# A change to a kernel

A Trainium2 kernel in raw Bass. Each change is traced through the code before it is run; then its result is given, and at the end why.

## The inputs

From the reference program:

~~~python
kernel_name = 'mk_adj_resnorm_d2_adj_r2_de5e19'
_drawn_inputs = setup_inputs
def setup_inputs(seed: int=0):
    np.random.seed(seed)
    _w = jnp.asarray
    def _rec_inputs():
        import jax
        import jax.numpy as jnp
        _gk = jax.random.key(seed)
        x = -9.806e-05 + 1 * jax.random.normal(jax.random.fold_in(_gk, 1), (2048, 64), jnp.float32)
        _a = jax.random.bernoulli(jax.random.fold_in(_gk, 2), 0.000976562, (2048, 2048))
        _af = _a.astype(jnp.float32)
        adj = _af
        return (x, adj)
    x, adj = _rec_inputs()
    def _L0_gnn_setup():
        import jax, jax.numpy as jnp
        import numpy as np
        N, D_IN, D_OUT = (4096, 64, 64)
        MAX_NEIGH = 100
        DECAY = 0.5
        key = jax.random.key(seed)
        k1, k2, k3, k4 = jax.random.split(key, 4)
        stdv = 1.0 / np.sqrt(D_OUT)
        inputs = {'input': jax.random.normal(k1, (N, D_IN), dtype=jnp.float32), 'adj': jax.random.randint(k2, (N, N), 0, 2).astype(jnp.float32), 'weight': jax.random.uniform(k3, (D_IN, D_OUT), minval=-stdv, maxval=stdv, dtype=jnp.float32), 'bias': jax.random.uniform(k4, (D_OUT,), minval=-stdv, maxval=stdv, dtype=jnp.float32)}
        return inputs
    _L0_gnn_all = _L0_gnn_setup()
    _L0_gnn_in = {k: v for k, v in _L0_gnn_all.items() if k in ('weight', 'bias')}
    del _L0_gnn_all
    def _L1_gnn_setup():
        import jax, jax.numpy as jnp
        import numpy as np
        N, D_IN, D_OUT = (8192, 64, 64)
        AVG_DEG = 32.0
        L2_EPS = 1e-12
        key = jax.random.key(seed)
        kx, ka, kw, kb = jax.random.split(key, 4)
        X = jax.random.normal(kx, (N, D_IN), dtype=jnp.float32)
        adj = (jax.random.uniform(ka, (N, N)) < AVG_DEG / N).astype(jnp.float32)
        bound = 1.0 / np.sqrt(2 * D_IN)
        W = jax.random.uniform(kw, (2 * D_IN, D_OUT), dtype=jnp.float32, minval=-bound, maxval=bound)
        b = jax.random.uniform(kb, (D_OUT,), dtype=jnp.float32, minval=-bound, maxval=bound)
        return {'X': X, 'adj': adj, 'W': W, 'b': b}
    _L1_gnn_all = _L1_gnn_setup()
    _L1_gnn_in = {k: v for k, v in _L1_gnn_all.items() if k in ('W', 'b')}
    del _L1_gnn_all
    return {'x': x, 'adj': adj, 'L0_gnn_weight': _L0_gnn_in['weight'], 'L0_gnn_bias': _L0_gnn_in['bias'], 'L1_gnn_W': _L1_gnn_in['W'], 'L1_gnn_b': _L1_gnn_in['b']}
def setup_inputs(seed=0):
    import zlib
    import numpy as np
    out = dict(_drawn_inputs(seed))
    spreads = {}
    factors = {'L1_gnn_b': 3.942}
    for name, (base, spread) in spreads.items():
        noise = np.random.default_rng([zlib.crc32(name.encode()), seed]).standard_normal(out[name].shape)
        drawn = base * np.exp(spread * noise) if base else spread * noise
        out[name] = jnp.asarray(drawn.astype(out[name].dtype))
    for name, factor in factors.items():
        out[name] = (out[name] * factor).astype(out[name].dtype)
    return out
~~~

## The kernel

This version passes the check below. Parts that the changes do not touch are left out, as marked.

~~~python
from contextlib import ExitStack
import concourse.bass as bass
from concourse import mybir
P = 128
N, D = 2048, 64
NB = N // P
PARTS = 3
PD = PARTS * D
CH = 512
RT = CH // P
Q = N // CH
QB = 4
RING = 7
TURNED = 6
PARAMS_AT = 5
GATES = (7, 8, 9)
FLIGHT = 2
WRING = 4
LAG = 3
BEHIND = 3
LEAD = 2
STEPS = 2 * NB
TICKS = STEPS + BEHIND
ORDER = (0, 1, 2, 3, 5, 4) + tuple(range(6, TICKS))
ENDS = (NB - 1 + LAG + LEAD, NB - 1 + LAG + LEAD + BEHIND + 1)
PT = NB // 2
XT0 = 7
SUP0 = 8
TS = 256
NEIGH = 100
EXP1 = 128
LN_EPS = 1e-5
SS_MIN = 1e-24
SUP_SCALE = 2.0 ** (127 - NEIGH)
BATCHES = ((0, 4), (4, 8), (8, 12), (12, 14), (14, 16))
LAST = (4,)
STORES = (0, 1, 2, 4, 3)
ALU = mybir.AluOpType
ACT = mybir.ActivationFunctionType
AX_X = mybir.AxisListType.X
# ... lines 41 to 43 left out
def build(nc, x, adj, w0, b0, w1, b1, out):
    with ExitStack() as ctx:
        def sb(name, shape, dt):
            return ctx.enter_context(nc.sbuf_tensor(name, shape, dt))
        def psum(name, shape, dt):
            return ctx.enter_context(nc.psum_tensor(name, shape, dt))
        def sem(name):
            return ctx.enter_context(nc.semaphore(name))
        stage = sb("stage", [P, RING, RT, QB * P], F32)
        adjT = sb("adjT", [P, Q, QB, RT, QB, P], BF16)
        nat = sb("nat", [P, TURNED, RT, QB * P], BF16)
# ... lines 55 to 57 left out
        left32 = sb("left32", [P, NB, D], F32)
        sup = sb("sup", [P, NB, PD], BF16)
# ... lines 60 to 73 left out
        xT = t1[:, :, :].rearrange("p (k t) d -> p k (t d)", t=2)
# ... lines 75 to 85 left out
        acc = psum("acc", [P, 2 * RT, TS], F32)
# ... lines 87 to 91 left out
        w0_loaded = sem("w0_loaded")
# ... lines 93 to 97 left out
        ident32_ready = sem("ident32_ready")
# ... lines 99 to 101 left out
        xT_done = sem("xT_done")
        xT_ready = sem("xT_ready")
        sup_done = sem("sup_done")
        sup_hi = sem("sup_hi")
        sup_left = sem("sup_left")
        sup_mid = sem("sup_mid")
        sup_ready = sem("sup_ready")
# ... lines 109 to 116 left out
        x1_ready = sem("x1_ready")
        y_hi = sem("y_hi")
        y_left = sem("y_left")
        y_mid = sem("y_mid")
        y_ready = sem("y_ready")
        diag_ready = sem("diag_ready")
        nat_loaded = [sem(f"nat_loaded{k}") for k in range(TURNED)]
        turned = [sem(f"turned{k}") for k in range(TURNED)]
        agg_done = sem("agg_done")
        chain = sem("chain")
        power_set = sem("power_set")
        degree_ready = [sem(f"degree_ready{k}") for k in range(len(BATCHES))]
        weighted = [sem(f"weighted{k}") for k in range(len(BATCHES))]
# ... lines 130 to 139 left out
        stored = sem("stored")
        def group_at(m):
            k, c = (m // 2, 0) if m % 2 == 0 else ((m - BEHIND) // 2, 1)
            return (2 * (k // (NB // 2)) + c, NB // 2 - 1 - k % (NB // 2)) if 0 <= k < NB else None
        units = sorted(((4 * j + BEHIND * c, 2 * (j // QB) + c, QB - 1 - j % QB) for j in range(2 * QB) for c in range(2)))
        units = [(q, k) for _, q, k in units]
        early_units, by_dma = units[:len(units) - TURNED], units[len(units) - TURNED:]
        def wait_adj(eng, u):
            eng.wait_ge(adj_loaded[u % RING], 16 * (u // RING + 1) - (16 if u % RING == 0 else 0))
        def turned_by_dma(m):
            q, bp = group_at(m)
            return (q, bp // 2) in by_dma
        fills = []
# ... lines 153 to 162 left out
            if group_at(m) and not turned_by_dma(m):
                fills.append(("adj", *group_at(m)))
        fills += [("x1T", 2), ("yu", 2), ("x1T", 3), ("yu", 3)]
        number = {f: i for i, f in enumerate(fills)}
        def step(q, b):
            return (q // 2) * NB + NB - 1 - b
        def batch(k):
            return slice(*BATCHES[k])
        def size(k):
            return BATCHES[k][1] - BATCHES[k][0]
        def rows(q):
            return slice(q * RT, q * RT + RT)
        x_v = x.rearrange("(t p) d -> p t d", p=P)
        out_v = out.rearrange("(t p) d -> p t d", p=P)
        adj_v = adj.rearrange("(c r p) (q n) -> c q p r n", r=RT, p=P, n=QB * P)
        block = ctx.enter_context(nc.Block())
        @block.sync
        def _(sp):
            def load_x(h):
                sp.dma_start(xs[:, h * PT:(h + 1) * PT, :], x_v[:, h * PT:(h + 1) * PT, :]).then_inc(x_loaded[h], 16)
            for r in range(RT):
                sp.dma_start(stage[:, 0, r, :], adj_v[0, QB - 1][:, r, :]).then_inc(adj_first[r], 16)
            load_x(1)
            for u in range(1, len(early_units)):
                q, k = early_units[u]
                if u == 3:
                    load_x(0)
                if u == PARAMS_AT:
                    sp.wait_ge(wd_zeroed, 2)
                    sp.dma_start(b0row[:, :], b0.partition_broadcast(P)).then_inc(par_loaded, 16)
                    sp.dma_start(b1row[:, :], b1.partition_broadcast(P)).then_inc(par_loaded, 16)
                    for h in range(2):
                        sp.dma_start(wd1[h * D:(h + 1) * D, h, 0, :], w1[D:2 * D, :]).then_inc(par_loaded, 16)
                        sp.dma_start(wd1[h * D:(h + 1) * D, h, 1, :], w1[0:D, :]).then_inc(par_loaded, 16)
                if u >= RING:
                    oq, ok = early_units[u - RING]
                    sp.wait_ge(tmp_full, number[("adj", oq, 2 * ok)] + 1)
                sp.dma_start(stage[:, u % RING, :, :], adj_v[q, k]).then_inc(adj_loaded[u % RING], 16)
            for i, (q, k) in enumerate(by_dma):
                sp.wait_ge(nat_loaded[i], 16)
                sp.dma_start_transpose(out=adjT[:, q, k, :, :, :].rearrange("p r b n -> p (r b) n"),
                                       in_=nat[:, i, :, :].rearrange("p r n -> p (r n)")).then_inc(turned[i], 16)
            for k in STORES:
                sp.wait_ge(out_ready[k], size(k))
                sp.dma_start(out_v[:, batch(k), :], xs[:, batch(k), :]).then_inc(stored, 16)
            sp.wait_ge(stored, 16 * len(BATCHES))
        @block.gpsimd
        def _(pool):
            nc.gpsimd.memset(ident32[:], 0.0).then_inc(zeroed, 1)
            nc.gpsimd.memset(ident16[:], 0.0).then_inc(zeroed, 1)
            nc.gpsimd.memset(suffix[:], -float(EXP1)).then_inc(zeroed, 1)
            nc.gpsimd.memset(rest[:], -float(EXP1)).then_inc(zeroed, 1)
            def select(t, op, fill, s=1):
                return nc.gpsimd.affine_select(out=t[:, :], in_=t[:, :], compare_op=op, fill=fill, base=0,
                                               pattern=[[-s, P]], channel_multiplier=s)
            pool.wait_ge(zeroed, 4)
            select(ident16, ALU.not_equal, 1.0).then_inc(consts, 1)
            select(ident32, ALU.not_equal, 1.0).then_inc(ident32_ready, 1)
            pool.wait_ge(consts, 1)
            select(suffix, ALU.is_ge, 0.0).then_inc(consts, 1)
            select(rest, ALU.is_ge, 0.0, -1).then_inc(consts, 1)
            pool.wait_ge(consts, 3)
            select(suffix, ALU.not_equal, float(EXP1 * NEIGH)).then_inc(consts, 1)
            select(rest, ALU.not_equal, -float(EXP1 * (NEIGH + 1))).then_inc(consts, 1)
            nc.gpsimd.memset(power[:, :], -0.5).then_inc(power_set, 1)
            pool.wait_ge(power_set, 1)
            nc.gpsimd.memset(ysp[:, :, PD:PD + 2], 1.0).then_inc(consts, 1)
            for i, (q, k) in enumerate(by_dma):
                if i < len(GATES):
                    wait_adj(pool, GATES[i])
                else:
                    pool.wait_ge(nat_loaded[i - FLIGHT], 16)
                nc.gpsimd.dma_start(nat[:, i, :, :], adj_v[q, k]).then_inc(nat_loaded[i], 16)
            for q in range(Q):
                pool.wait_ge(cnt_done[q % 2], min(step(q, RT * q) + 2, (q // 2 + 1) * NB))
                for b in range(RT * q, RT * q + RT):
                    d = adjT[:, q, b // QB, b % RT, b % QB, :]
                    nc.gpsimd.tensor_tensor(d, d, ident16[:, :], ALU.add).then_inc(diag_ready, 1)
            def norm_power(k):
                pool.wait_ge(clamped[k], 1)
                nc.gpsimd.tensor_tensor(small[:, 3, batch(k)], square[:, batch(k)], power[:, 0:size(k)],
                                        ALU.pow).then_inc(norm_ready[k], 1)
            def spread_power(k):
                pool.wait_ge(spread_ready[k], size(k) // 2)
                nc.gpsimd.tensor_scalar(small[:, 0, batch(k)], stats[:, 0, batch(k), 2], 1.0 / D, LN_EPS, ALU.mult,
                                        ALU.add).then_inc(variance_ready[k], 1)
                pool.wait_ge(variance_ready[k], 1)
                nc.gpsimd.tensor_tensor(small[:, 1, batch(k)], small[:, 0, batch(k)], power[:, 0:size(k)],
                                        ALU.pow).then_inc(root_ready[k], 1)
# ... lines 252 to 260 left out
        def _(act):
            act.wait_ge(wd_zeroed, 2)
            for h in range(2):
                act.dma_start(wd0[h * D:(h + 1) * D, h, :], w0).then_inc(w0_loaded, 16)
            act.wait_ge(table_fed, 1)
            act.wait_ge(eps_set, 1)
            nc.scalar.activation(root[:, 0, 0:1], square[:, 0:1], ACT.Sqrt)
            def copy_xT():
                act.wait_ge(xT_done, 1)
                nc.scalar.copy(xT[:, 4:8, :], acc[:, 2:4, :].rearrange("p a (b n) -> p (a b) n", n=P)).then_inc(xT_ready, 1)
            def sup_high():
                act.wait_ge(sup_done, 1)
                nc.scalar.activation(sup[:, PT:NB, 0:D], acc[:, 6:8, :].rearrange("p a (b d) -> p (a b) d", d=D),
                                     ACT.Copy, scale=SUP_SCALE).then_inc(sup_hi, 1)
            def sup_middle():
                act.wait_ge(sup_left, 1)
                nc.scalar.copy(sup[:, PT:NB, D:2 * D], left32[:, PT:NB, :]).then_inc(sup_mid, 1)
            def spread_root0(q):
                act.wait_ge(measured, 2 * (q + 1))
                nc.scalar.activation(root[:, 0, rows(q)], stats[:, 0, rows(q), 2], ACT.Sqrt, bias=eps[:, 0:1],
                                     scale=4.0 / D).then_inc(rooted, 1)
            def weights(c, n):
                act.wait_ge(cnt_done[c], n + 1)
                if n >= WRING:
                    act.wait_ge(w_used[c], n - WRING + 1)
                nc.scalar.activation(wts[:, c, n % WRING, :].bitcast(I16), cnt[:, c, :], ACT.Relu).then_inc(w_ready[c], 1)
            def copy_x1T(q):
                n = number[("x1T", q)]
                act.wait_ge(tmp_full, n + 1)
                nc.scalar.copy(x1T[:, q % 2, :, :],
                               tmp[:, n % 2, 0:2 * P].rearrange("p (k n) -> p k n", k=2)).then_inc(tmp_read[n % 2], 1)
            def y_high(q):
                n = number[("yu", q)]
                act.wait_ge(tmp_full, n + 1)
                nc.scalar.copy(ysp[:, rows(q), 0:D],
                               tmp[:, n % 2, :].rearrange("p (t s d) -> p t s d", t=RT, s=2)[:, :, 0, :]).then_inc(y_hi, 1)
            def y_middle(q):
                act.wait_ge(y_left, q + 1)
                nc.scalar.copy(ysp[:, rows(q), D:2 * D], left32[:, rows(q), :]).then_inc(y_mid, 1)
            for tick in range(TICKS):
                if tick == BEHIND + 1:
                    weights(1, tick - BEHIND)
                if tick < STEPS:
                    weights(0, tick)
                if tick == 0:
                    copy_xT()
                if tick == 1:
                    sup_high()
                if tick == 2:
                    sup_middle()
                if tick == SUP0 - 1:
                    act.wait_ge(tmp_read[number[("sup", 0)] % 2], number[("sup", 0)] // 2 + 1)
                    nc.scalar.copy(sup[:, 0:PT, 0:D], sup32[:, :, :]).then_inc(sup_hi, 1)
                if tick == SUP0 + 1:
                    act.wait_ge(sup_left, 2)
                    nc.scalar.copy(sup[:, 0:PT, D:2 * D], left32[:, 0:PT, :]).then_inc(sup_mid, 1)
                for q in range(2):
                    if tick == ENDS[q] + 1:
                        spread_root0(q)
                    if tick == ENDS[q] + 3:
                        copy_x1T(q)
                    if tick == ENDS[q] + 4:
                        y_high(q)
                    if tick == ENDS[q] + 5:
                        y_middle(q)
                if tick >= BEHIND and tick != BEHIND + 1:
                    weights(1, tick - BEHIND)
            spread_root0(2)
            copy_x1T(2)
            spread_root0(3)
            y_high(2)
            y_middle(2)
# ... lines 333 to 335 left out
            def weigh_u(k):
                act.wait_ge(degree_ready[k], 1)
                for t in range(*BATCHES[k]):
                    nc.scalar.activation(u1[:, t, :], u1[:, t, :], ACT.Copy,
                                         scale=degree[:, t:t + 1]).then_inc(weighted[k], 1)
            def relu(k):
                act.wait_ge(z_ready[k], 1)
                nc.scalar.activation(t1[:, batch(k), :], t0[:, batch(k), :], ACT.Relu).then_inc(relued[k], 1)
            def shift_scale(k):
                act.wait_ge(shift_ready[k], 1)
                for t in range(*BATCHES[k]):
                    nc.scalar.activation(t2[:, t, :], t1[:, t, :], ACT.Identity, bias=small[:, 2, t:t + 1],
                                         scale=small[:, 3, t:t + 1]).then_inc(scaled[k], 1)
            def output(k):
                act.wait_ge(root_ready[k], 1)
                for t in range(*BATCHES[k]):
                    nc.scalar.activation(xs[:, t, :], t0[:, t, :], ACT.Copy,
                                         scale=small[:, 1, t:t + 1]).then_inc(out_ready[k], 1)
            def norm_root(k):
                act.wait_ge(clamped[k], 1)
                nc.scalar.activation(root[:, 1, batch(k)], square[:, batch(k)], ACT.Sqrt).then_inc(root_ready[k], 1)
            def spread_root(k):
                act.wait_ge(variance_ready[k], 1)
                nc.scalar.activation(root[:, 0, batch(k)], small[:, 0, batch(k)], ACT.Sqrt).then_inc(root_ready[k], 1)
# ... lines 360 to 377 left out
        def _(dve):
            steps = [0]
            def link(ins):
                steps[0] += 1
                ins.then_inc(chain, 1)
                dve.wait_ge(chain, steps[0])
            def tmp_bank(f):
                n = number[f]
                dve.wait_ge(tmp_full, n + 1)
                return tmp[:, n % 2, :]
            def spread(v):
                return v.unsqueeze(2).to_broadcast([P, v.shape[1], D])
            def measure(k, v, data):
                for t in range(v.start, v.stop, 2):
                    yield nc.vector.bn_stats(stats[:, k, t:t + 2, :].rearrange("p s c -> p (s c)"),
                                             data[:, t:t + 2, :].rearrange("p t d -> p d t"))
            def inverse_root(v):
                y, h = small[:, 0, v], small[:, 1, v]
                link(nc.vector.reciprocal(y, root[:, 0, v]))
                link(nc.vector.scalar_tensor_tensor(out=h, in0=y, scalar=-4.0 / D, in1=y, op0=ALU.mult, op1=ALU.mult))
                link(nc.vector.scalar_tensor_tensor(out=h, in0=stats[:, 0, v, 2], scalar=D * LN_EPS, in1=h,
                                                    op0=ALU.add, op1=ALU.mult))
                link(nc.vector.scalar_tensor_tensor(out=h, in0=h, scalar=3.0, in1=y, op0=ALU.add, op1=ALU.mult))
            def finish_layer0(q, part):
                v = rows(q)
                c = q % 2
                if part == 0:
                    dve.wait_ge(w_used[c], (q // 2 + 1) * NB)
                    sums = acc[:, c * RT:(c + 1) * RT, 0:PD].rearrange("p t (k d) -> p t d k", k=PARTS)
                    nc.vector.reduce_sum(t0[:, v, :], sums, AX_X).then_inc(acc_read, 1)
                if part == 1:
                    dve.wait_ge(acc_read, q + 1)
                    link(nc.vector.tensor_tensor(t0[:, v, :], t0[:, v, :], xs[:, v, :], ALU.add))
                if part == 2:
                    for stat in measure(0, v, t0):
                        stat.then_inc(measured, 1)
                if part == 3:
                    dve.wait_ge(measured, 2 * (q + 1))
                    link(nc.vector.scalar_tensor_tensor(out=t2[:, v, :], in0=spread(stats[:, 0, v, 1]), scalar=-1.0,
                                                        in1=t0[:, v, :], op0=ALU.mult, op1=ALU.add))
                if part == 4:
                    dve.wait_ge(rooted, q + 1)
                    inverse_root(v)
                    nc.vector.tensor_tensor(x1[:, v, :], t2[:, v, :], spread(small[:, 1, v]),
                                            ALU.mult).then_inc(x1_ready, 1)
                if part == 6:
                    bank = tmp_bank(("yu", q)).rearrange("p (t s d) -> p t s d", t=RT, s=2)
                    dve.wait_ge(y_hi, q + 1)
                    nc.vector.tensor_tensor(left32[:, v, :], bank[:, :, 0, :], ysp[:, v, 0:D],
                                            ALU.subtract).then_inc(y_left, 1)
                    nc.vector.tensor_tensor(u1[:, v, :], bank[:, :, 1, :],
                                            b1row[:, :].unsqueeze(1).to_broadcast([P, RT, D]),
                                            ALU.add).then_inc(tmp_read[number[("yu", q)] % 2], 1)
                if part == 7:
                    dve.wait_ge(y_mid, q + 1)
                    nc.vector.tensor_tensor(ysp[:, v, 2 * D:3 * D], left32[:, v, :], ysp[:, v, D:2 * D],
                                            ALU.subtract).then_inc(y_ready, 1)
            nc.vector.memset(square[:, 0:1], 1.0).then_inc(table_fed, 1)
            nc.vector.memset(eps[:, :], 4 * LN_EPS).then_inc(eps_set, 1)
            nc.vector.memset(wd0[:], 0.0).then_inc(wd_zeroed, 1)
            nc.vector.memset(wd1[:], 0.0).then_inc(wd_zeroed, 1)
            for m in ORDER:
                if m == BEHIND + 2:
                    dve.wait_ge(sup_hi, 1)
                    nc.vector.scalar_tensor_tensor(out=left32[:, PT:NB, :],
                                                   in0=acc[:, 6:8, :].rearrange("p a (b d) -> p (a b) d", d=D),
                                                   scalar=SUP_SCALE, in1=sup[:, PT:NB, 0:D],
                                                   op0=ALU.mult, op1=ALU.subtract).then_inc(sup_left, 1)
                if m == BEHIND + 1:
                    dve.wait_ge(sup_mid, 1)
                    nc.vector.tensor_tensor(sup[:, PT:NB, 2 * D:3 * D], left32[:, PT:NB, :], sup[:, PT:NB, D:2 * D],
                                            ALU.subtract).then_inc(sup_ready, 1)
                if m == XT0:
                    bank = tmp_bank(("xT", 0))
                    nc.vector.tensor_copy(xT[:, 0:4, :], bank.rearrange("p (k n) -> p k n", k=4)).then_inc(
                        tmp_read[number[("xT", 0)] % 2], 1)
                if m == SUP0:
                    bank = tmp_bank(("sup", 0))
                    nc.vector.tensor_scalar(sup32[:, :, :], bank.rearrange("p (t d) -> p t d", t=PT), SUP_SCALE,
                                            None, ALU.mult).then_inc(tmp_read[number[("sup", 0)] % 2], 1)
                if m == SUP0 + 2:
                    dve.wait_ge(sup_hi, 2)
                    nc.vector.tensor_tensor(left32[:, 0:PT, :], sup32[:, :, :], sup[:, 0:PT, 0:D],
                                            ALU.subtract).then_inc(sup_left, 1)
                if m == SUP0 + 4:
                    dve.wait_ge(sup_mid, 2)
                    nc.vector.tensor_tensor(sup[:, 0:PT, 2 * D:3 * D], left32[:, 0:PT, :], sup[:, 0:PT, D:2 * D],
                                            ALU.subtract).then_inc(sup_ready, 1)
                if m == ENDS[0] - 1:
                    dve.wait_ge(par_loaded, 16 * 6)
                    dve.wait_ge(x_loaded[0], 16)
                    dve.wait_ge(x_loaded[1], 16)
                    link(nc.vector.tensor_tensor(xs[:, :, :], xs[:, :, :],
                                                 b0row[:, :].unsqueeze(1).to_broadcast([P, NB, D]), ALU.add))
                for q in (0, 1):
                    if ENDS[q] <= m < ENDS[q] + 8:
                        finish_layer0(q, m - ENDS[q])
                if group_at(m) and not turned_by_dma(m):
                    q, bp = group_at(m)
                    bank = tmp_bank(("adj", q, bp))
                    nc.vector.tensor_copy(adjT[:, q, bp // 2, :, bp % 2 * 2:bp % 2 * 2 + 2, :],
                                          bank.bitcast(BF16).rearrange("p (r k n) -> p r k n", r=RT, k=2)).then_inc(
                        tmp_read[number[("adj", q, bp)] % 2], 1)
            for q, part in ((2, 0), (2, 1), (2, 2), (2, 3), (2, 4), (3, 0), (3, 1), (3, 2), (3, 3), (3, 4), (2, 6), (2, 7),
# ... lines 482 to 484 left out
            def done(ins, k, name):
                steps[0] += 1
                ins.then_inc(chain, 1)
                made[k, name] = steps[0]
            def need(k, name):
                dve.wait_ge(chain, made[k, name])
            def sums(k):
                g, r = BATCHES[k][0] // RT, BATCHES[k][0] % RT
                return agg[g][:, r:r + size(k), :]
            def own_spread(k):
                for t in range(BATCHES[k][0], BATCHES[k][1], 2):
                    done(nc.vector.bn_stats(stats[:, 2, t:t + 2, :].rearrange("p s c -> p (s c)"),
                                            x1[:, t:t + 2, :].rearrange("p t d -> p d t")), k, "own_stats")
                need(k, "own_stats")
                done(nc.vector.tensor_scalar(own[:, batch(k)], stats[:, 2, batch(k), 2], 1.0 / D, LN_EPS, ALU.mult,
                                             ALU.add), k, "own_spread")
            def clip(k):
                dve.wait_ge(agg_done, k + 1)
                nc.vector.tensor_scalar(degree[:, batch(k)], sums(k)[:, :, PD], 1.0, None, ALU.max).then_inc(degree_ready[k], 1)
            def total(k):
                dve.wait_ge(agg_done, k + 1)
                done(nc.vector.reduce_sum(t0[:, batch(k), :], sums(k)[:, :, 0:PD].rearrange("p t (k d) -> p t d k", k=PARTS),
                                          AX_X), k, "total")
            def limit(k):
                dve.wait_ge(degree_ready[k], 1)
                done(nc.vector.scalar_tensor_tensor(out=bound[:, batch(k)], in0=degree[:, batch(k)], scalar=SS_MIN,
                                                    in1=degree[:, batch(k)], op0=ALU.mult, op1=ALU.mult), k, "limit")
            def add_u(k):
                need(k, "total")
                dve.wait_ge(weighted[k], size(k))
                nc.vector.tensor_tensor(t0[:, batch(k), :], t0[:, batch(k), :], u1[:, batch(k), :],
                                        ALU.add).then_inc(z_ready[k], 1)
            def norm_stats(k):
                dve.wait_ge(relued[k], 1)
                for stat in measure(1, batch(k), t1):
                    done(stat, k, "norm_stats")
            def mean_square(k):
                need(k, "norm_stats")
                done(nc.vector.scalar_tensor_tensor(out=square[:, batch(k)], in0=stats[:, 1, batch(k), 1], scalar=float(D),
                                                    in1=stats[:, 1, batch(k), 1], op0=ALU.mult, op1=ALU.mult), k, "mean_square")
            def add_spread(k):
                need(k, "mean_square")
                done(nc.vector.tensor_tensor(square[:, batch(k)], square[:, batch(k)], stats[:, 1, batch(k), 2], ALU.add),
                     k, "add_spread")
            def clamp(k):
                need(k, "add_spread")
                need(k, "limit")
                nc.vector.tensor_tensor(square[:, batch(k)], square[:, batch(k)], bound[:, batch(k)],
                                        ALU.max).then_inc(clamped[k], 1)
            def shift_mean(k):
                need(k, "norm_stats")
                if k in LAST:
                    need(k, "norm_inverse")
                else:
                    dve.wait_ge(norm_ready[k], 1)
                nc.vector.scalar_tensor_tensor(out=small[:, 2, batch(k)], in0=stats[:, 1, batch(k), 1], scalar=-1.0,
                                               in1=small[:, 3, batch(k)], op0=ALU.mult, op1=ALU.mult).then_inc(shift_ready[k], 1)
            def centre(k):
                need(k, "norm_stats")
                done(nc.vector.scalar_tensor_tensor(out=t2[:, batch(k), :], in0=spread(stats[:, 1, batch(k), 1]), scalar=-1.0,
                                                    in1=t1[:, batch(k), :], op0=ALU.mult, op1=ALU.add), k, "centre")
            def scale(k):
                need(k, "centre")
                if k in LAST:
                    need(k, "norm_inverse")
                else:
                    dve.wait_ge(norm_ready[k], 1)
                nc.vector.tensor_tensor(t2[:, batch(k), :], t2[:, batch(k), :], spread(small[:, 3, batch(k)]),
                                        ALU.mult).then_inc(scaled[k], size(k))
            def add_x1(k):
                dve.wait_ge(scaled[k], size(k))
                done(nc.vector.tensor_tensor(t0[:, batch(k), :], t2[:, batch(k), :], x1[:, batch(k), :], ALU.add), k, "add_x1")
            def spread_stats(k):
                need(k, "add_x1")
                for stat in measure(0, batch(k), t0):
                    stat.then_inc(spread_ready[k], 1)
# ... lines 561 to 568 left out
            def product(k):
                dve.wait_ge(relued[k], 1)
                done(nc.vector.tensor_tensor(t3[:, 0:size(k), :], t1[:, batch(k), :], x1[:, batch(k), :], ALU.mult), k, "product")
            def covariance(k):
                need(k, "product")
                done(nc.vector.reduce_sum(small[:, 4, batch(k)], t3[:, 0:size(k), :], AX_X), k, "covariance")
            def norm_recip(k):
                dve.wait_ge(clamped[k], 1)
                done(nc.vector.reciprocal(small[:, 5, batch(k)], square[:, batch(k)]), k, "norm_recip")
            def share(k):
                need(k, "norm_recip")
                done(nc.vector.scalar_tensor_tensor(out=small[:, 6, batch(k)], in0=stats[:, 1, batch(k), 2], scalar=1.0 / D,
                                                    in1=small[:, 5, batch(k)], op0=ALU.mult, op1=ALU.mult), k, "share")
            def fixed(k):
                need(k, "share")
                need(k, "own_spread")
                done(nc.vector.tensor_tensor(small[:, 6, batch(k)], small[:, 6, batch(k)], own[:, batch(k)], ALU.add),
                     k, "fixed")
            def norm_first(k):
                dve.wait_ge(root_ready[k], 1)
                need(k, "norm_recip")
                done(nc.vector.tensor_tensor(small[:, 7, batch(k)], root[:, 1, batch(k)], small[:, 5, batch(k)], ALU.mult),
                     k, "norm_first")
            def norm_half(k):
                dve.wait_ge(root_ready[k], 1)
                done(nc.vector.scalar_tensor_tensor(out=small[:, 8, batch(k)], in0=root[:, 1, batch(k)], scalar=-0.5,
                                                    in1=root[:, 1, batch(k)], op0=ALU.mult, op1=ALU.mult), k, "norm_half")
            def norm_error(k):
                need(k, "norm_half")
                need(k, "norm_recip")
                done(nc.vector.tensor_tensor(small[:, 8, batch(k)], small[:, 8, batch(k)], small[:, 5, batch(k)], ALU.mult),
                     k, "norm_error")
            def norm_inverse(k):
                need(k, "norm_error")
                need(k, "norm_first")
                done(nc.vector.scalar_tensor_tensor(out=small[:, 3, batch(k)], in0=small[:, 8, batch(k)], scalar=1.5,
                                                    in1=small[:, 7, batch(k)], op0=ALU.add, op1=ALU.mult), k, "norm_inverse")
            def cross(k):
                need(k, "norm_inverse")
                need(k, "covariance")
                done(nc.vector.scalar_tensor_tensor(out=small[:, 4, batch(k)], in0=small[:, 4, batch(k)], scalar=2.0 / D,
                                                    in1=small[:, 3, batch(k)], op0=ALU.mult, op1=ALU.mult), k, "cross")
            def variance(k):
                need(k, "cross")
                need(k, "fixed")
                nc.vector.tensor_tensor(small[:, 0, batch(k)], small[:, 4, batch(k)], small[:, 6, batch(k)],
                                        ALU.add).then_inc(variance_ready[k], 1)
            def spread_recip(k):
                dve.wait_ge(variance_ready[k], 1)
                done(nc.vector.reciprocal(small[:, 9, batch(k)], small[:, 0, batch(k)]), k, "spread_recip")
            def spread_first(k):
                dve.wait_ge(root_ready[k], 2)
                need(k, "spread_recip")
                done(nc.vector.tensor_tensor(small[:, 10, batch(k)], root[:, 0, batch(k)], small[:, 9, batch(k)], ALU.mult),
                     k, "spread_first")
            def spread_half(k):
                dve.wait_ge(root_ready[k], 2)
                done(nc.vector.scalar_tensor_tensor(out=small[:, 11, batch(k)], in0=root[:, 0, batch(k)], scalar=-0.5,
                                                    in1=root[:, 0, batch(k)], op0=ALU.mult, op1=ALU.mult), k, "spread_half")
            def spread_error(k):
                need(k, "spread_half")
                need(k, "spread_recip")
                done(nc.vector.tensor_tensor(small[:, 11, batch(k)], small[:, 11, batch(k)], small[:, 9, batch(k)], ALU.mult),
                     k, "spread_error")
            def spread_inverse(k):
                need(k, "spread_error")
                need(k, "spread_first")
                done(nc.vector.scalar_tensor_tensor(out=small[:, 1, batch(k)], in0=small[:, 11, batch(k)], scalar=1.5,
                                                    in1=small[:, 10, batch(k)], op0=ALU.add, op1=ALU.mult), k, "spread_inverse")
# ... lines 638 to 715 left out
        def _(pe):
            def tmp_bank(f):
                n = number[f]
                if n >= 2:
                    pe.wait_ge(tmp_read[n % 2], n // 2)
                return tmp[:, n % 2, :]
            def read(f):
                n = number[f]
                pe.wait_ge(tmp_read[n % 2], n // 2 + 1)
            def transpose_adj(m):
                q, bp = group_at(m)
                u = units.index((q, bp // 2))
                wait_adj(pe, u)
                bank = tmp_bank(("adj", q, bp)).bitcast(BF16)
                halves = stage[:, u % RING, :, :].bitcast(BF16)
                for k in range(2):
                    for r in range(RT):
                        j0 = ((2 * bp + k) % QB) * P
                        last = nc.tensor.transpose(bank[:, (2 * r + k) * P:(2 * r + k + 1) * P],
                                                   halves[:, r, 2 * j0 + 1:2 * (j0 + P):2], ident16[:, :])
                last.then_inc(tmp_full, 1)
# ... lines 737 to 748 left out
            def where(c, n):
                return 2 * (n // NB) + c, NB - 1 - n % NB
            def block_of(q, b):
                return adjT[:, q, b // QB, :, b % QB, :]
            def count(c, n):
                q, b = where(c, n)
                if n >= 1:
                    pe.wait_ge(w_ready[c], n)
                if (q, b // QB) in by_dma:
                    pe.wait_ge(turned[by_dma.index((q, b // QB))], 16)
                else:
                    read(("adj", q, b // 2))
                if b < NB - 1:
                    nc.tensor.matmul(cnt[:, c, :], rest[:, :], block_of(q, b + 1), start=False, stop=False,
                                     skip_group_check=True)
                nc.tensor.matmul(cnt[:, c, :], suffix[:, :], block_of(q, b), start=(b == NB - 1), stop=True,
                                 skip_group_check=True).then_inc(cnt_done[c], 1)
            def weigh(c, n):
                q, b = where(c, n)
                pe.wait_ge(w_ready[c], n + 1)
                if q < 2 and b in (NB - 1, PT - 1):
                    pe.wait_ge(sup_ready, 1 if b >= PT else 2)
                if b == NB - 1 and q >= 2:
                    pe.wait_ge(acc_read, q - 1)
                for r in range(RT):
                    last = nc.tensor.matmul(acc[:, c * RT + r, 0:PD], wts[:, c, n % WRING, r * P:(r + 1) * P],
                                            sup[:, b, :], start=(b == NB - 1 and r % 2 == 0), stop=(b == 0),
                                            skip_group_check=True)
                last.then_inc(w_used[c], 1)
            def transpose_x1(q):
                bank = tmp_bank(("x1T", q))
                pe.wait_ge(x1_ready, q + 1)
                for k in range(2):
                    t = q * RT + 2 * k
                    last = nc.tensor.transpose(bank[:, k * P:(k + 1) * P],
                                               x1[:, t:t + 2, :].rearrange("p t d -> p (t d)"), ident32[:, :])
                last.then_inc(tmp_full, 1)
# ... lines 786 to 794 left out
            def aggregate(g, blocks, tiles=range(RT)):
# ... lines 796 to 803 left out
                return last
            def transpose_x(h, bank):
                pe.wait_ge(x_loaded[h], 16)
                for k in range(4):
                    t = h * PT + 2 * k
                    last = nc.tensor.transpose(bank(k), xs[:, t:t + 2, :].rearrange("p t d -> p (t d)"), ident32[:, :])
                return last
            def support(h, bank):
                for k in range(4):
                    last = nc.tensor.matmul(bank(k), xT[:, 4 * h + k, :], wd0[:, :, :].rearrange("p t d -> p (t d)"),
                                            start=True, stop=True)
                return last
            def quarter(bank):
                return lambda k: bank[:, k * P:(k + 1) * P]
            def acc_bank(t):
                return lambda k: acc[:, t + k // 2, (k % 2) * P:(k % 2 + 1) * P]
            pe.wait_ge(consts, 1)
            transpose_first()
            pe.wait_ge(consts, 6)
            early = range(0, PT)
            third = range(PT, PT + RT)
            fourth = range(PT + RT, NB)
            def turn_adj(m):
                if m < TICKS and group_at(m) and not turned_by_dma(m):
                    transpose_adj(m)
            for n in range(BEHIND):
                count(0, n)
                if n == 0:
                    pe.wait_ge(ident32_ready, 1)
                    transpose_x(1, acc_bank(2)).then_inc(xT_done, 1)
                if n == 1:
                    pe.wait_ge(w0_loaded, 32)
                    pe.wait_ge(xT_ready, 1)
                    support(1, acc_bank(6)).then_inc(sup_done, 1)
            turn_adj(BEHIND)
            count(0, BEHIND)
            count(1, 0)
            turn_adj(BEHIND + 2)
            count(1, 1)
            turn_adj(BEHIND + 1)
            weigh(0, 0)
            count(0, BEHIND + 1)
            weigh(0, 1)
            turn_adj(BEHIND + 3)
            for tick in range(BEHIND + 2, TICKS):
# ... lines 849 to 853 left out
                if m == XT0:
                    transpose_x(0, quarter(tmp_bank(("xT", 0)))).then_inc(tmp_full, 1)
                if m == SUP0:
                    bank = tmp_bank(("sup", 0))
# ... lines 858 to 902 left out
_INS = ['x', 'adj', 'L0_gnn_weight', 'L0_gnn_bias', 'L1_gnn_W', 'L1_gnn_b']
_OUTS = [((N, D), 'float32')]
def kernel(**inputs):
# ... lines 906 to 911 left out
    for name in _INS:
        a = _np.ascontiguousarray(inputs[name])
        arrays[f"in_{name}_dram"] = a
        args.append(nc.dram_tensor(f"in_{name}_dram", a.shape, _mybir.dt.from_np(a.dtype), kind="ExternalInput").ap())
    for i, (shape, dtype) in enumerate(_OUTS):
        dt = _mybir.dt.from_np(_np.dtype(dtype))
        args.append(nc.dram_tensor(f"out_{i}_dram", shape, dt, kind="ExternalOutput").ap())
# ... lines 919 to 922 left out
~~~

## The check

Each version is built for the chip and then run in the instruction-level simulator with its race detector on. The run must end, and the outputs must be finite and agree with the reference within bounds. A version can fail by a data race, a semaphore race, a deadlock, NaN or inf, wrong values, a read of memory that it has not written, or a refusal by the build. The simulator fills memory that was never written with NaN and refuses most reads of bytes that still belong to an earlier tile. The race detector takes semaphore waits and drains, with what follows from them, as order. Queue order serves between TensorE's matmuls and transposes, except in the row-tile case below; on another engine it does not order a compute instruction's write after an earlier compute instruction's read, whatever the distance. It also counts as data races, when nothing orders them, two engines on one PSUM bank and 32-partition quadrant, reads included; two matmuls from different row tiles of one tiling mode into one bank and quadrant; and two Pool instructions in which different Q7 cores both read or both write the same 16 partitions, the cores being counted from each operand's start partition. A wait on an engine's compute instruction covers its earlier compute instructions. Most reads of SBUF or PSUM bytes last written under another tensor's name are refused, padding included.

## Change 1, to the kernel above

~~~diff
--- before.py
+++ after.py
@@ -10,11 +10,10 @@
 RT = CH // P
 Q = N // CH
 QB = 4
-RING = 7
-TURNED = 6
+RING = 8
+TURNED = 4
 PARAMS_AT = 5
-GATES = (7, 8, 9)
-FLIGHT = 2
+PACKS = (19, 20, 21, 23)
 WRING = 4
 LAG = 3
 BEHIND = 3
@@ -120,7 +119,7 @@
         y_mid = sem("y_mid")
         y_ready = sem("y_ready")
         diag_ready = sem("diag_ready")
-        nat_loaded = [sem(f"nat_loaded{k}") for k in range(TURNED)]
+        nat_ready = sem("nat_ready")
         turned = [sem(f"turned{k}") for k in range(TURNED)]
         agg_done = sem("agg_done")
         chain = sem("chain")
@@ -143,7 +142,7 @@
             return (2 * (k // (NB // 2)) + c, NB // 2 - 1 - k % (NB // 2)) if 0 <= k < NB else None
         units = sorted(((4 * j + BEHIND * c, 2 * (j // QB) + c, QB - 1 - j % QB) for j in range(2 * QB) for c in range(2)))
         units = [(q, k) for _, q, k in units]
-        early_units, by_dma = units[:len(units) - TURNED], units[len(units) - TURNED:]
+        by_dma = units[len(units) - TURNED:]
         def wait_adj(eng, u):
             eng.wait_ge(adj_loaded[u % RING], 16 * (u // RING + 1) - (16 if u % RING == 0 else 0))
         def turned_by_dma(m):
@@ -166,6 +165,8 @@
         number = {f: i for i, f in enumerate(fills)}
         def step(q, b):
             return (q // 2) * NB + NB - 1 - b
+        def part(h):
+            return slice(NB - 4 * (h + 1), NB - 4 * h)
         def batch(k):
             return slice(*BATCHES[k])
         def size(k):
@@ -183,8 +184,8 @@
             for r in range(RT):
                 sp.dma_start(stage[:, 0, r, :], adj_v[0, QB - 1][:, r, :]).then_inc(adj_first[r], 16)
             load_x(1)
-            for u in range(1, len(early_units)):
-                q, k = early_units[u]
+            for u in range(1, len(units)):
+                q, k = units[u]
                 if u == 3:
                     load_x(0)
                 if u == PARAMS_AT:
@@ -195,11 +196,11 @@
                         sp.dma_start(wd1[h * D:(h + 1) * D, h, 0, :], w1[D:2 * D, :]).then_inc(par_loaded, 16)
                         sp.dma_start(wd1[h * D:(h + 1) * D, h, 1, :], w1[0:D, :]).then_inc(par_loaded, 16)
                 if u >= RING:
-                    oq, ok = early_units[u - RING]
+                    oq, ok = units[u - RING]
                     sp.wait_ge(tmp_full, number[("adj", oq, 2 * ok)] + 1)
                 sp.dma_start(stage[:, u % RING, :, :], adj_v[q, k]).then_inc(adj_loaded[u % RING], 16)
             for i, (q, k) in enumerate(by_dma):
-                sp.wait_ge(nat_loaded[i], 16)
+                sp.wait_ge(nat_ready, RT * (i + 1))
                 sp.dma_start_transpose(out=adjT[:, q, k, :, :, :].rearrange("p r b n -> p (r b) n"),
                                        in_=nat[:, i, :, :].rearrange("p r n -> p (r n)")).then_inc(turned[i], 16)
             for k in STORES:
@@ -227,12 +228,6 @@
             nc.gpsimd.memset(power[:, :], -0.5).then_inc(power_set, 1)
             pool.wait_ge(power_set, 1)
             nc.gpsimd.memset(ysp[:, :, PD:PD + 2], 1.0).then_inc(consts, 1)
-            for i, (q, k) in enumerate(by_dma):
-                if i < len(GATES):
-                    wait_adj(pool, GATES[i])
-                else:
-                    pool.wait_ge(nat_loaded[i - FLIGHT], 16)
-                nc.gpsimd.dma_start(nat[:, i, :, :], adj_v[q, k]).then_inc(nat_loaded[i], 16)
             for q in range(Q):
                 pool.wait_ge(cnt_done[q % 2], min(step(q, RT * q) + 2, (q // 2 + 1) * NB))
                 for b in range(RT * q, RT * q + RT):
@@ -265,16 +260,9 @@
             act.wait_ge(table_fed, 1)
             act.wait_ge(eps_set, 1)
             nc.scalar.activation(root[:, 0, 0:1], square[:, 0:1], ACT.Sqrt)
-            def copy_xT():
-                act.wait_ge(xT_done, 1)
-                nc.scalar.copy(xT[:, 4:8, :], acc[:, 2:4, :].rearrange("p a (b n) -> p (a b) n", n=P)).then_inc(xT_ready, 1)
-            def sup_high():
-                act.wait_ge(sup_done, 1)
-                nc.scalar.activation(sup[:, PT:NB, 0:D], acc[:, 6:8, :].rearrange("p a (b d) -> p (a b) d", d=D),
-                                     ACT.Copy, scale=SUP_SCALE).then_inc(sup_hi, 1)
-            def sup_middle():
-                act.wait_ge(sup_left, 1)
-                nc.scalar.copy(sup[:, PT:NB, D:2 * D], left32[:, PT:NB, :]).then_inc(sup_mid, 1)
+            def sup_middle(h):
+                act.wait_ge(sup_left, h + 1)
+                nc.scalar.copy(sup[:, part(h), D:2 * D], left32[:, part(h), :]).then_inc(sup_mid, 1)
             def spread_root0(q):
                 act.wait_ge(measured, 2 * (q + 1))
                 nc.scalar.activation(root[:, 0, rows(q)], stats[:, 0, rows(q), 2], ACT.Sqrt, bias=eps[:, 0:1],
@@ -300,19 +288,19 @@
             for tick in range(TICKS):
                 if tick == BEHIND + 1:
                     weights(1, tick - BEHIND)
+                if tick == BEHIND:
+                    weights(1, 0)
                 if tick < STEPS:
                     weights(0, tick)
-                if tick == 0:
-                    copy_xT()
-                if tick == 1:
-                    sup_high()
-                if tick == 2:
-                    sup_middle()
+                if tick == BEHIND - 1:
+                    sup_middle(0)
+                if tick == BEHIND:
+                    sup_middle(1)
                 if tick == SUP0 - 1:
                     act.wait_ge(tmp_read[number[("sup", 0)] % 2], number[("sup", 0)] // 2 + 1)
                     nc.scalar.copy(sup[:, 0:PT, 0:D], sup32[:, :, :]).then_inc(sup_hi, 1)
                 if tick == SUP0 + 1:
-                    act.wait_ge(sup_left, 2)
+                    act.wait_ge(sup_left, 3)
                     nc.scalar.copy(sup[:, 0:PT, D:2 * D], left32[:, 0:PT, :]).then_inc(sup_mid, 1)
                 for q in range(2):
                     if tick == ENDS[q] + 1:
@@ -323,7 +311,7 @@
                         y_high(q)
                     if tick == ENDS[q] + 5:
                         y_middle(q)
-                if tick >= BEHIND and tick != BEHIND + 1:
+                if tick > BEHIND + 1:
                     weights(1, tick - BEHIND)
             spread_root0(2)
             copy_x1T(2)
@@ -432,18 +420,23 @@
                     dve.wait_ge(y_mid, q + 1)
                     nc.vector.tensor_tensor(ysp[:, v, 2 * D:3 * D], left32[:, v, :], ysp[:, v, D:2 * D],
                                             ALU.subtract).then_inc(y_ready, 1)
+            def pack(i):
+                u = len(units) - TURNED + i
+                wait_adj(dve, u)
+                for r in range(RT):
+                    nc.vector.tensor_copy(nat[:, i, r, :], stage[:, u % RING, r, :]).then_inc(nat_ready, 1)
             nc.vector.memset(square[:, 0:1], 1.0).then_inc(table_fed, 1)
             nc.vector.memset(eps[:, :], 4 * LN_EPS).then_inc(eps_set, 1)
             nc.vector.memset(wd0[:], 0.0).then_inc(wd_zeroed, 1)
             nc.vector.memset(wd1[:], 0.0).then_inc(wd_zeroed, 1)
-            for m in ORDER:
-                if m == BEHIND + 2:
+            for m in range(TICKS):
+                if m == 2:
                     dve.wait_ge(sup_hi, 1)
                     nc.vector.scalar_tensor_tensor(out=left32[:, PT:NB, :],
                                                    in0=acc[:, 6:8, :].rearrange("p a (b d) -> p (a b) d", d=D),
                                                    scalar=SUP_SCALE, in1=sup[:, PT:NB, 0:D],
                                                    op0=ALU.mult, op1=ALU.subtract).then_inc(sup_left, 1)
-                if m == BEHIND + 1:
+                if m == 3:
                     dve.wait_ge(sup_mid, 1)
                     nc.vector.tensor_tensor(sup[:, PT:NB, 2 * D:3 * D], left32[:, PT:NB, :], sup[:, PT:NB, D:2 * D],
                                             ALU.subtract).then_inc(sup_ready, 1)
@@ -472,6 +465,8 @@
                 for q in (0, 1):
                     if ENDS[q] <= m < ENDS[q] + 8:
                         finish_layer0(q, m - ENDS[q])
+                if m in PACKS:
+                    pack(PACKS.index(m))
                 if group_at(m) and not turned_by_dma(m):
                     q, bp = group_at(m)
                     bank = tmp_bank(("adj", q, bp))
@@ -766,8 +761,8 @@
             def weigh(c, n):
                 q, b = where(c, n)
                 pe.wait_ge(w_ready[c], n + 1)
-                if q < 2 and b in (NB - 1, PT - 1):
-                    pe.wait_ge(sup_ready, 1 if b >= PT else 2)
+                if q < 2 and b in (NB - 1, NB - 5, PT - 1):
+                    pe.wait_ge(sup_ready, {NB - 1: 1, NB - 5: 2, PT - 1: 3}[b])
                 if b == NB - 1 and q >= 2:
                     pe.wait_ge(acc_read, q - 1)
                 for r in range(RT):
@@ -808,8 +803,8 @@
                     t = h * PT + 2 * k
                     last = nc.tensor.transpose(bank(k), xs[:, t:t + 2, :].rearrange("p t d -> p (t d)"), ident32[:, :])
                 return last
-            def support(h, bank):
-                for k in range(4):
+            def support(h, bank, parts=range(4)):
+                for k in parts:
                     last = nc.tensor.matmul(bank(k), xT[:, 4 * h + k, :], wd0[:, :, :].rearrange("p t d -> p (t d)"),
                                             start=True, stop=True)
                 return last
@@ -826,19 +821,19 @@
             def turn_adj(m):
                 if m < TICKS and group_at(m) and not turned_by_dma(m):
                     transpose_adj(m)
-            for n in range(BEHIND):
-                count(0, n)
-                if n == 0:
-                    pe.wait_ge(ident32_ready, 1)
-                    transpose_x(1, acc_bank(2)).then_inc(xT_done, 1)
-                if n == 1:
-                    pe.wait_ge(w0_loaded, 32)
-                    pe.wait_ge(xT_ready, 1)
-                    support(1, acc_bank(6)).then_inc(sup_done, 1)
+            count(0, 0)
+            pe.wait_ge(ident32_ready, 1)
+            transpose_x(1, acc_bank(2)).then_inc(xT_done, 1)
+            count(0, 1)
+            pe.wait_ge(w0_loaded, 32)
+            pe.wait_ge(xT_ready, 1)
+            support(1, acc_bank(6), (2, 3)).then_inc(sup_done, 1)
             turn_adj(BEHIND)
-            count(0, BEHIND)
+            count(0, 2)
+            support(1, acc_bank(6), (0, 1)).then_inc(sup_done, 1)
             count(1, 0)
             turn_adj(BEHIND + 2)
+            count(0, 3)
             count(1, 1)
             turn_adj(BEHIND + 1)
             weigh(0, 0)
~~~

### Trace

1. The diff in order.
 - Constants: `RING` 7 to 8, `TURNED` 6 to 4, `GATES` and `FLIGHT` removed, `PACKS` added.
 - Semaphores: the `nat_loaded` list becomes the single `nat_ready`.
 - `early_units` is removed. `part(h)` is added at build level.
 - SP: all 16 units go through `stage`. Each transposing DMA waits `nat_ready`.
 - Pool: the `nat` loads are removed.
 - ACT: `copy_xT` and `sup_high` are removed. `sup_middle` takes a half `h`. The left-half copy waits `sup_left` 3. The order of `weights` moves.
 - DVE: `pack` is added, `ORDER` becomes `range(TICKS)`, and the two `sup` blocks move to m == 2 and m == 3.
 - PE: `weigh` waits `sup_ready` 1, 2, 3. `support` takes `parts`. The prologue is unrolled.

2. Space. `stage` per partition is 8*4*512*4 = 65536 bytes, formerly 57344, so it grows 8192. `nat` is 4*4*512*2 = 16384, formerly 24576, so it shrinks 8192. The net change is zero, and no space refusal follows.

3. Names. `GATES`, `FLIGHT` and `nat_loaded` were used in the removed Pool block, and `nat_loaded` also in the SP wait that is replaced. `early_units` appears in no remaining printed line. In the DVE function, `for q, part in (...)` makes `part` a local there and `finish_layer0` has it as a parameter. The new `part(h)` is called only in ACT's `sup_middle`, so the shadowing harms nothing.

4. Does the slot ring stay sound? `units` has 16 entries, and `by_dma` is units 12 to 15. For u = 8, `units[0]` = (0, 3), and SP waits on `number[("adj", 0, 6)] + 1`, the later of that unit's two fills. For u = 15, `units[7]` is an early unit, so its key exists. `wait_adj` for u = 12 uses slot 4 and asks 16*(12//8+1) = 32, which is its second load. For u = 8 it asks 32 - 16 = 16, because unit 0 went through `adj_first`. The ring arithmetic closes.

5. Is `pack` legal and ordered? `nc.vector.tensor_copy(nat[:, i, r, :], stage[:, u % RING, r, :])` casts F32 to BF16 in SBUF on VectorE, which is legal. It runs four times per unit, so `nat_ready` reaches 4, 8, 12, 16, and SP waits `RT * (i + 1)` with the same values. The transposing DMA reads only after four completed copies, all from one engine. At m = 19 the pack needs unit 12, whose slot 4 is freed by the fill of unit 4. Later unit loads use other slots. This place closes.

6. `xT`: who writes blocks 4 to 7? `support(1, ...)` reads `xT[:, 4 * h + k, :]`, blocks 4..7 for h = 1. In the passing kernel the writer is ACT's `copy_xT`:
 `nc.scalar.copy(xT[:, 4:8, :], acc[:, 2:4, :]...).then_inc(xT_ready, 1)`.
 The diff deletes both the definition and the call at tick 0. The printed DVE lines write `xT[:, 0:4, :]` at m == `XT0` only, and increment `tmp_read`. No added line writes `xT[:, 4:8, :]`.

7. The wait stays. PE's new prologue is `count(0, 0)`, `pe.wait_ge(ident32_ready, 1)`, `transpose_x(1, acc_bank(2)).then_inc(xT_done, 1)`, `count(0, 1)`, `pe.wait_ge(w0_loaded, 32)`, `pe.wait_ge(xT_ready, 1)`. The question is whether anything still raises `xT_ready`. No printed increment of it remains, and the diff adds none. The functions left out in part (aggregate, multiply_x1, output, transpose_first, kernel) have no visible tie to it. In the passing code one wait at 1 paired with one increment in `copy_xT`. After the change `xT_ready` stays 0, so PE stops there, before any `support` matmul.

8. The second chain, `sup_hi`. The deleted `sup_high` held the first increment. The remaining one is ACT at tick `SUP0 - 1` = 7, for the left half. DVE at m == 2 executes `dve.wait_ge(sup_hi, 1)`. ACT at tick `BEHIND - 1` = 2 runs `weights(0, 2)` and then `sup_middle(0)`, which does `act.wait_ge(sup_left, 1)`. `sup_left` is raised by DVE only after its m == 2 wait. So DVE waits for ACT's tick 7, while ACT at tick 2 waits for DVE. That is a cycle even if `xT_ready` were raised.

9. The counts also disagree further on. DVE raises `sup_left` once at m == 2 and once at `SUP0 + 2`, 2 in all. `sup_middle(1)` at tick 3 asks 2, and the left-half copy at tick 9 asks 3. DVE raises `sup_ready` at m == 3 and at `SUP0 + 4`, again 2, while `weigh` asks 3 at b = `PT - 1`. So the consumers were split into two halves and a quarter scheme, but the DVE producers still work on `PT:NB` whole. Each of these waits is unreachable by itself.

10. Does a race come before the stop? Up to it, PE writes `cnt` bank 0 by `count(0, 0)` and `count(0, 1)`. The second waits `w_ready[0]` 1, after ACT has read `cnt`. `weights(0, 1)` waits `cnt_done[0]` 2. The transposes into `acc` banks 2 and 3 have no reader now. DVE's first fill copy waits `tmp_full` and raises `tmp_read`, which `count` reads. The adjacency loads into fresh slots 1..7 touch nothing in use, and unit 8 waits on the fill of unit 0. `transpose_first` is not shown in full, but it is unchanged. Nothing unordered appears before the stop.

11. Could the never-written `xT[:, 4:8, :]` be read first and give a refusal? The read lies behind `pe.wait_ge(xT_ready, 1)` on the same queue, so it is never reached. Likewise DVE's read of `sup[:, PT:NB, 0:D]` lies behind the `sup_hi` wait.

12. Does the DVE order of m = 4 before 5 matter, when PE fills 3, 5, 4? It is a possible later mismatch, depending on the left-out `fills` lines. DVE never gets past m = 2, so it decides nothing.

13. Weighing. The certain faults are `xT_ready` with no producer, the DVE and ACT cycle over `sup_hi` and `sup_left`, and the counts of 3 that only 2 increments feed. All are on every schedule and all end in a stop. PE meets `xT_ready` first. No race, build refusal or bad read is reached before that. The forecast is that PE, ACT and DVE stay blocked in the first ticks and the run does not end.

Verdict before the run: it deadlocks (chance of passing: 2 in 100).

### Result

The version deadlocked.

~~~text
DeadlockException: Deadlock detected!
simulate(): machine quiescent with 43 timeline(s) still parked — deadlock:
  core 0 I-134: parked on SemWait { wait: SyncWait { sync_type: semaphore, id: 132, ant_name: Some("cnt_done0"), wait_mode: sem_ge_imm, wait_value: Some(16), wait_reg: None }, receive_overhead_ns: 35 }
  core 0 I-190: parked on SemWait { wait: SyncWait { sync_type: semaphore, id: 132, ant_name: Some("cnt_done0"), wait_mode: sem_ge_imm, wait_value: Some(3), wait_reg: None }, receive_overhead_ns: 8 }
[cut]
~~~

## Trying a fix

Steps 7 to 9 found it. In the cut message, `cnt_done0` 3 is ACT's `weights(0, 2)` and 16 Pool's first wait: PE stops at `xT_ready` after two counts. DVE must supply the deleted copies by halves; `part`, local to DVE, needs renaming.

~~~diff
--- before.py
+++ after.py
@@ -166,5 +166,5 @@
         def step(q, b):
             return (q // 2) * NB + NB - 1 - b
-        def part(h):
+        def sup_rows(h):
             return slice(NB - 4 * (h + 1), NB - 4 * h)
         def batch(k):
@@ -263,5 +263,5 @@
             def sup_middle(h):
                 act.wait_ge(sup_left, h + 1)
-                nc.scalar.copy(sup[:, part(h), D:2 * D], left32[:, part(h), :]).then_inc(sup_mid, 1)
+                nc.scalar.copy(sup[:, sup_rows(h), D:2 * D], left32[:, sup_rows(h), :]).then_inc(sup_mid, 1)
             def spread_root0(q):
                 act.wait_ge(measured, 2 * (q + 1))
@@ -426,4 +426,17 @@
                 for r in range(RT):
                     nc.vector.tensor_copy(nat[:, i, r, :], stage[:, u % RING, r, :]).then_inc(nat_ready, 1)
+            def sup_high_left(h):
+                v = sup_rows(h)
+                source = acc[:, 7 - h, :].rearrange("p (b d) -> p b d", d=D)
+                dve.wait_ge(sup_done, h + 1)
+                nc.vector.tensor_scalar(sup[:, v, 0:D], source, SUP_SCALE, None, ALU.mult).then_inc(sup_hi, 1)
+                dve.wait_ge(sup_hi, h + 1)
+                nc.vector.scalar_tensor_tensor(out=left32[:, v, :], in0=source, scalar=SUP_SCALE, in1=sup[:, v, 0:D],
+                                               op0=ALU.mult, op1=ALU.subtract).then_inc(sup_left, 1)
+            def sup_low(h):
+                v = sup_rows(h)
+                dve.wait_ge(sup_mid, h + 1)
+                nc.vector.tensor_tensor(sup[:, v, 2 * D:3 * D], left32[:, v, :], sup[:, v, D:2 * D],
+                                        ALU.subtract).then_inc(sup_ready, 1)
             nc.vector.memset(square[:, 0:1], 1.0).then_inc(table_fed, 1)
             nc.vector.memset(eps[:, :], 4 * LN_EPS).then_inc(eps_set, 1)
@@ -431,14 +444,12 @@
             nc.vector.memset(wd1[:], 0.0).then_inc(wd_zeroed, 1)
             for m in range(TICKS):
-                if m == 2:
-                    dve.wait_ge(sup_hi, 1)
-                    nc.vector.scalar_tensor_tensor(out=left32[:, PT:NB, :],
-                                                   in0=acc[:, 6:8, :].rearrange("p a (b d) -> p (a b) d", d=D),
-                                                   scalar=SUP_SCALE, in1=sup[:, PT:NB, 0:D],
-                                                   op0=ALU.mult, op1=ALU.subtract).then_inc(sup_left, 1)
-                if m == 3:
-                    dve.wait_ge(sup_mid, 1)
-                    nc.vector.tensor_tensor(sup[:, PT:NB, 2 * D:3 * D], left32[:, PT:NB, :], sup[:, PT:NB, D:2 * D],
-                                            ALU.subtract).then_inc(sup_ready, 1)
+                if m == 1:
+                    dve.wait_ge(xT_done, 1)
+                    nc.vector.tensor_copy(xT[:, 4:8, :],
+                                          acc[:, 2:4, :].rearrange("p a (b n) -> p (a b) n", n=P)).then_inc(xT_ready, 1)
+                if m in (2, 3):
+                    sup_high_left(m - 2)
+                if m in (3, 4):
+                    sup_low(m - 3)
                 if m == XT0:
                     bank = tmp_bank(("xT", 0))
@@ -450,9 +461,9 @@
                                             None, ALU.mult).then_inc(tmp_read[number[("sup", 0)] % 2], 1)
                 if m == SUP0 + 2:
-                    dve.wait_ge(sup_hi, 2)
+                    dve.wait_ge(sup_hi, 3)
                     nc.vector.tensor_tensor(left32[:, 0:PT, :], sup32[:, :, :], sup[:, 0:PT, 0:D],
                                             ALU.subtract).then_inc(sup_left, 1)
                 if m == SUP0 + 4:
-                    dve.wait_ge(sup_mid, 2)
+                    dve.wait_ge(sup_mid, 3)
                     nc.vector.tensor_tensor(sup[:, 0:PT, 2 * D:3 * D], left32[:, 0:PT, :], sup[:, 0:PT, D:2 * D],
                                             ALU.subtract).then_inc(sup_ready, 1)
~~~

DVE now raises `xT_ready`, and `sup_hi`, `sup_left`, `sup_mid` and `sup_ready` each total 3. `acc` 6 and 7 share a bank: the m == 2 fill copy, awaited by `count(0, 2)`, orders the first half's reads before PE's second `support`. `sup_low(0)` follows the second half's reads, so `sup_ready` 1 covers them for `weigh(1, 0)`. The left-out fill order, likely `ORDER`, and the extra adjacency fills among later `tmp` fills remain the risk. Passing is likelier than not. Chance of passing: 77 in 100.

The patched version passed the check.

The run confirms that the producers and counts suffice in the simulator; the patched version was not run on a chip. The patch cures the fault, keeps the change's halves, and gives DVE the work that the change took from ACT. Copies on ACT were not tried, so the forecast's "must" is not shown. The patch copies `xT[:, 4:8, :]` whole; only the `sup` work goes by halves. No hunk was tried alone, so the rename is unproven by itself. The forecast's fill order was a guess at left-out lines, and the pass does not show them. The check found no other fault. The message's 16 is Pool's first wait on `cnt_done[0]`, not its first wait of all. The two printed waits would be the same with PE stopped in `count(0, 2)`; that PE stops earlier, at `xT_ready`, follows from the code.

## Why change 1 failed

The deciding rule comes from the code: a wait never ends when the increments left in the code cannot reach its value, or when one that it needs can come only after that wait. Before the change, ACT's `copy_xT` and `sup_high` supplied the increment of `xT_ready` and the first of `sup_hi` at ticks 0 and 1, and neither lay behind a wait that needed it. A chip would hang too; the Trainium skill, in Debugging Trainium Hangs, lists unsatisfiable semaphore waits as a usual cause.

The trace in hindsight. Steps 6 and 7 decided it.

Step 9 is false in "Each of these waits is unreachable by itself". `sup_middle(1)` asks `sup_left` 2, and two increments are printed. It fails because the second lies behind DVE's `sup_hi` 2, while one `sup_hi` increment is left, a mismatch the trace missed.

The stop of step 8 is real, but its path is not the one given there and again in step 13. With `xT_ready` raised, ACT would wait in `weights(0, 2)` for PE, and PE in `count(0, 2)` for DVE's copy, which lies behind DVE's `sup_hi` wait. ACT would not reach its `sup_left` wait. Neither that stop nor the count mismatches of step 9 were run alone.

Step 3 holds for the failing version, but a DVE helper that called `part(h)` would have met the local `part`; the patch renames it. Step 10 calls `acc` 2 and 3 banks; they are the two halves of one PSUM bank, which changes nothing in its conclusion. Step 12 is settled for this kernel: the patched version keeps `range(TICKS)` and passed, so copying m = 4 before 5 did no harm there.

To carry over. When a change deletes or moves an increment, list every wait on that semaphore and check that the increments left reach its value without lying behind that wait; when a stage is split into parts, recount increments against each later wait value.
